# A change to a kernel

A Trainium2 kernel in Tile. Each change is traced through the code before it is run; then its result is given, and at the end why.

## The inputs

From the reference program:

~~~python
kernel_name = 'mk_decoder_postln_d4_seqx_r8_b645d0'
~~~

The reference program's inputs, by name, type and shape:

~~~text
x: float32 [4, 512, 128]
ctx_1024: float32 [4, 154, 128]
mask_BxSxS2_ik1: int32 [4, 512, 154]
mask_Bx1xSxS2_bk1: bool [4, 1, 512, 154]
L0_attn_Wq: float32 [128, 128]
L0_attn_bq: float32 [128]
L0_attn_Wk: float32 [128, 128]
L0_attn_bk: float32 [128]
L0_attn_Wv: float32 [128, 128]
L0_attn_bv: float32 [128]
L0_attn_Wo: float32 [128, 128]
L0_attn_bo: float32 [128]
L0_xattn_Wq: float32 [128, 128]
L0_xattn_bq: float32 [128]
L0_xattn_Wk: float32 [128, 128]
L0_xattn_bk: float32 [128]
L0_xattn_Wv: float32 [128, 128]
L0_xattn_bv: float32 [128]
L0_xattn_gamma: float32 [128]
L0_xattn_beta: float32 [128]
L0_ffn_w1_w: float32 [512, 128]
L0_ffn_w1_s: float32 [512]
L0_ffn_w2_w: float32 [512, 128]
L0_ffn_w2_s: float32 [512]
L0_ffn_h1_w: float32 [512, 512]
L0_ffn_h1_s: float32 [512]
L0_ffn_h2_w: float32 [512, 512]
L0_ffn_h2_s: float32 [512]
L0_ffn_w3_w: float32 [128, 512]
L0_ffn_w3_s: float32 [128]
L1_attn_W_in: float32 [128, 512]
L1_attn_conv_w: float32 [256, 4]
L1_attn_conv_b: float32 [256]
L1_attn_W_x: float32 [256, 40]
L1_attn_W_dt: float32 [8, 256]
L1_attn_b_dt: float32 [256]
L1_attn_A_log: float32 [256, 16]
L1_attn_D: float32 [256]
L1_attn_W_out: float32 [256, 128]
L1_xattn_Wq: float32 [128, 128]
L1_xattn_bq: float32 [128]
L1_xattn_Wk: float32 [128, 128]
L1_xattn_bk: float32 [128]
L1_xattn_Wv: float32 [128, 128]
L1_xattn_bv: float32 [128]
L1_xattn_Wo: float32 [128, 128]
L1_xattn_bo: float32 [128]
L1_ffn_w_q: float32 [128, 512]
L1_ffn_w_k: float32 [128, 512]
L1_ffn_w_gate: float32 [128, 64]
L1_ffn_value_experts: float32 [8, 8, 128, 64]
L1_ffn_output_experts: float32 [8, 8, 64, 128]
L2_attn_w_q: float32 [128, 1024]
L2_attn_w_kv: float32 [128, 1024]
L2_attn_w_o: float32 [1024, 128]
L2_attn_k_weights: float32 [1, 16, 1, 64]
L2_xattn_Wq: float32 [128, 128]
L2_xattn_bq: float32 [128]
L2_xattn_Wk: float32 [128, 128]
L2_xattn_bk: float32 [128]
L2_xattn_Wv: float32 [128, 128]
L2_xattn_bv: float32 [128]
L2_xattn_Wo: float32 [128, 128]
L2_xattn_bo: float32 [128]
L2_ffn_dw_kernel: float32 [128, 1, 3]
L2_ffn_dw_bias: float32 [128]
L2_ffn_pw_w: float32 [128, 128]
L2_ffn_pw_b: float32 [128]
L2_ffn_router_w: float32 [8, 128]
L2_ffn_router_b: float32 [8]
L2_ffn_expert_w: float32 [8, 128, 128]
L2_ffn_expert_b: float32 [8, 128]
L2_ffn_out_w: float32 [128, 128]
L2_ffn_out_b: float32 [128]
L2_ffn_norm_w: float32 [128]
L2_ffn_ff_down_w: float32 [32, 128]
L2_ffn_ff_down_b: float32 [32]
L2_ffn_ff_up_w: float32 [128, 32]
L2_ffn_ff_up_b: float32 [128]
L3_attn_W_down: float32 [128, 128]
L3_attn_tokeys: float32 [16, 8, 8]
L3_attn_toqueries: float32 [16, 8, 8]
L3_attn_tovalues: float32 [16, 8, 8]
L3_attn_W_unify: float32 [128, 128]
L3_attn_b_unify: float32 [128]
L3_xattn_Wq: float32 [128, 128]
L3_xattn_Wk: float32 [128, 128]
L3_xattn_Wv: float32 [128, 128]
L3_xattn_Wo: float32 [128, 128]
L3_ffn_shared_gate: float32 [128, 352]
L3_ffn_shared_up: float32 [128, 352]
L3_ffn_shared_down: float32 [352, 128]
L3_ffn_routed_gate: float32 [7, 128, 352]
L3_ffn_routed_up: float32 [7, 128, 352]
L3_ffn_routed_down: float32 [7, 352, 128]
L3_ffn_Wr: float32 [128, 7]
L3_ffn_routing_bias: float32 [7]
~~~

## The kernel

This version passes the check below. Parts that the changes do not touch are left out, as marked.

~~~python
from contextlib import ExitStack
import numpy as np
import concourse.bass as bass
import concourse.tile as tile
from concourse import mybir
from concourse._compat import with_exitstack
from concourse.masks import make_causal_mask, make_identity
F32 = mybir.dt.float32
BF16 = mybir.dt.bfloat16
U8 = mybir.dt.uint8
I32 = mybir.dt.int32
# ... lines 12 to 17 stand in the diff
H, DK = 16, 8
KC = 154
KR = KC - P
WMAX = {True: 9344, False: 3136}
MASKED = -float(2**100)
LAYERS = [
    "L0_attn", "L0_xattn", "L0_ffn",
    "L1_attn", "L1_xattn", "L1_ffn",
    "L2_attn", "L2_xattn", "L2_ffn",
    "L3_attn", "L3_xattn", "L3_ffn",
# ... lines 28 to 41 left out
def _heads(w):
# ... lines 43 to 45 left out
    out[..., :DK] = w.reshape(n, 4, 4, DK)
# ... lines 47 to 61 left out
def _layer_params(name, p):
    if name == "L0_attn":
        cos, sin = _rope_tables()
        return dict(
            cos=cos, sin=sin,
            wq=_heads(p["Wq"].T), wk=_heads(p["Wk"].T), bq=_head_bias(p["bq"]), bk=_head_bias(p["bk"], 1.0),
            wv=p["Wv"].T, bv=_rows(p["bv"]), wo=p["Wo"].T, bo=_rows(p["bo"]),
# ... lines 69 to 97 left out
        return dict(wq=p["w_q"], wk=p["w_k"], wg=p["w_gate"], ve=ve, oe=oe)
    if name == "L2_attn":
        return dict(wq=p["w_q"], wkv=p["w_kv"], kw=_cols(p["k_weights"]), wo=_fold(p["w_o"]))
    if name == "L2_ffn":
        return dict(
# ... lines 103 to 109 left out
    if name == "L3_attn":
        return dict(
            wd=p["W_down"], wq=_heads(_block_diag(p["toqueries"])), wk=_heads(_block_diag(p["tokeys"])),
            bk=_head_bias(np.zeros(P, np.float32), 1.0),
            wv=_block_diag(p["tovalues"]), wo=p["W_unify"], bo=_rows(p["b_unify"]),
        )
    if name == "L3_ffn":
# ... lines 117 to 121 left out
        dn = full.reshape(8, 3, P, P).transpose(2, 0, 1, 3).reshape(P, -1)
        return dict(wr=p["Wr"], rb=_rows(p["routing_bias"]), gate=gate, up=up, dn=dn)
    raise KeyError(name)
@with_exitstack
def decoder_kernel(ctx: ExitStack, tc: tile.TileContext, x, ctxT, mask1, mask3, packs, offsets, out, layers):
    nc = tc.nc
    PSUM = bass.MemoryType.PSUM
    const = ctx.enter_context(tc.tile_pool(name="const", bufs=1))
# ... lines 130 to 144 stand in the diff
    weights = {}
    def load_weights(i):
        name = layers[i]
        n = packs[name].shape[1]
        large = name.endswith("ffn")
        w = wpool.tile([P, WMAX[large]], F32, tag=f"w{large}", name=f"w_{name}", bufs=1 if large else 2)
        for at in range(0, n, 2048):
            to = min(n, at + 2048)
            nc.sync.dma_start(w[:, at:to], packs[name][:, at:to])
        weights[name] = {k: w[:, a : a + m] for k, (a, m) in offsets[name].items()}
    load_weights(0)
    ctx_sb = const.tile([P, B, KC], F32, name="ctx_sb")
    nc.scalar.dma_start(ctx_sb, ctxT.rearrange("b d k -> d b k"))
    mk3 = const.tile([P, B * NT, KC], U8, name="mk3")
    nc.scalar.dma_start(mk3, mask3.rearrange("b o (t p) k -> p (b o t) k", p=P))
    mk1 = const.tile([P, B * NT, KC], U8, name="mk1")
    ident = const.tile([P, P], F32, name="ident")
    make_identity(nc, ident)
# ... lines 163 to 173 left out
    with tc.tile_pool(name="mask_raw", bufs=1) as mp:
        raw = mp.tile([P, B * NT, KC], I32, name="raw")
        nc.scalar.dma_start(raw, mask1.rearrange("b (t p) k -> p (b t) k", p=P))
        nc.vector.tensor_scalar(mk1, raw, 0.0, None, ALU.is_equal)
    identb = const.tile([P, P], BF16, name="identb")
    nc.vector.tensor_copy(identb, ident)
    diag = const.tile([P, 4], F32, name="diag")
# ... lines 181 to 189 left out
    nmbuf = []
# ... lines 191 to 194 left out
    state = {"x": xres, "xT": None}
    turn = [0]
    def evacuate(dst, src):
        turn[0] ^= 1
        if turn[0]:
            nc.scalar.copy(dst, src)
        else:
            nc.vector.tensor_copy(dst, src)
    def ln_stats(ys, n, tag):
        mv = small.tile([P, n, 2], F32, tag=f"mv{tag}", name=f"mv{tag}")
        for t in range(n):
            st = small.tile([P, 6], F32, tag="st", name="st")
            nc.vector.bn_stats(st, ys[:, t, :])
            nc.vector.bn_aggr(mv[:, t, :], st)
# ... lines 209 to 212 left out
    def normed(dst, ys, n, tag):
        mv, rs = ln_stats(ys, n, tag)
        for t in range(n):
            nc.vector.tensor_scalar(
                dst[:, t, :], ys[:, t, :], mv[:, t, 0:1], rs[:, t : t + 1], ALU.subtract, ALU.mult
            )
    def transposed4(dst, src):
        pt = psum_t("pt4")
        for t in range(NT):
            nc.tensor.transpose(pt[:, t * P : (t + 1) * P], src[:, t, :], ident)
        evacuate(dst, pt)
    def finish(b, ys, new, last):
        xs = new["x"][:, b * NT : (b + 1) * NT, :]
        normed(xs, ys, NT, "f")
        if last:
            nc.sync.dma_start(out[b].rearrange("(t p) d -> p t d", p=P), xs)
        else:
# ... lines 230 to 297 stand in the diff
        ptv = pt.rearrange("p (t g k) -> p t g k", t=NT, g=4)
        rec = small.tile([P, NT, 4], F32, tag="rec", name="rec")
        nc.vector.reciprocal(rec, ptv[:, :, :, DK])
# ... lines 301 to 387 stand in the diff
            sin = w["sin"].rearrange("p (t d) -> p t d", t=NT)
            half = D // 2
# ... lines 390 to 415 stand in the diff
            bqs = scaled_bias(w, scale, pool)
            kls, v2s = [], []
            for i in range(2):
                kl = pool.tile([P, 4, 4, 32], F32, name=f"kl{i}", bufs=1)
                nc.gpsimd.memset(kl, 0.0)
                kls.append(kl)
                v2 = pool.tile([P, 4, 4, 32], F32, name=f"v2{i}", bufs=1)
                nc.gpsimd.memset(v2, 0.0)
                nc.gpsimd.tensor_copy(
# ... lines 425 to 570 stand in the diff
                    m["zt"][:, j, :].rearrange("p (s d) -> p s d", d=DK), ot[:, :, :DK],
                    rec[:, :, None].to_broadcast([P, 16, DK]), ALU.mult,
                )
# ... lines 574 to 587 stand in the diff
        cross_attention(w, new, last, DK ** -0.5, mask=mk1)
    def l2_xattn(w, new, last):
        cross_attention(w, new, last, DK ** -0.5)
    def l3_xattn(w, new, last):
        cross_attention(w, new, last, DK ** -0.5, mask=mk3)
    def causal_pair(qt, c, qT, kT, v1, o, ap):
        n = (qt + 1) * P
        sc = psum2("scc")
        for r in range(2):
            rows = slice(64 * r, 64 * r + 64)
            nc.tensor.matmul(
                sc[:, r, :n], lhsT=qT[rows, c, qt * P : n], rhs=kT[rows, c, :n], start=True, stop=True
            )
        nc.vector.tensor_tensor(
            sc[:, :, qt * P : n], sc[:, :, qt * P : n], cmask[:, None, :].to_broadcast([P, 2, P]), ALU.add
        )
        nm = small.tile([P, 2], F32, tag="nm", name="nm")
        nc.vector.tensor_reduce(nm, sc[:, :, :n], AX.X, ALU.max, negate=True)
        pr = ap.tile([P, 2, S], F32, tag="pr", name="pr")
        for r in range(2):
            nc.scalar.activation(pr[:, r, :n], sc[:, r, :n], AF.Exp, bias=nm[:, r : r + 1])
        av = psum_a("avc")
        for r in range(2):
            pt = psum_t("ptc")
            for kt in range(qt + 1):
                nc.tensor.transpose(pt[:, kt * P : (kt + 1) * P], pr[:, r, kt * P : (kt + 1) * P], ident)
            pT = ap.tile([P, NT, P], F32, tag="pT", name="pT")
            evacuate(pT.rearrange("p t q -> p (t q)")[:, :n], pt[:, :n])
            for kt in range(qt + 1):
                nc.tensor.matmul(
                    av[:, r * 65 : r * 65 + 65], lhsT=pT[:, kt, :], rhs=v1[:, kt, 2 * c + r, :],
# ... lines 619 to 633 left out
    def l1_ffn(w, new, last):
        NH, NE, DH = 8, 8, 64
        with tc.tile_pool(name="sha", bufs=1) as pool, tc.tile_pool(name="shb", bufs=2) as ap:
            for b in range(B):
                src = state["xT"][:, b, :]
                qT = pool.tile([P, 4, S], F32, tag="qT", name="qT")
                kT = pool.tile([P, 4, S], F32, tag="kT", name="kT")
# ... lines 641 to 660 left out
                for t in range(NT):
                    for c in range(NH // 2):
# ... lines 663 to 669 left out
                        tmp = ap.tile([P, 2, DH, NE], F32, tag="vtmp", name="vtmp")
# ... lines 671 to 675 left out
                ys = pool.tile([P, NT, D], F32, tag="ys", name="ys", bufs=1)
# ... lines 677 to 706 left out
    def l2_attn(w, new, last):
        NH, DH, NC = 16, 64, 8
        with tc.tile_pool(name="kva", bufs=1) as pool, tc.tile_pool(name="kvb", bufs=2) as ap:
# ... lines 710 to 713 left out
                qT = pool.tile([P, NC, S], F32, tag="qT", name="qT")
                kT = pool.tile([P, NC, S], F32, tag="kT", name="kT")
# ... lines 716 to 719 left out
                        nc.tensor.matmul(ps[:, r, :], lhsT=w["wq"][:, c * P : (c + 1) * P], rhs=src, start=True, stop=True)
# ... lines 721 to 738 left out
                ys = pool.tile([P, NT, D], F32, tag="ys", name="ys", bufs=1)
# ... lines 740 to 750 left out
                    oT = ap.tile([P, NC, P], F32, tag="oT", name="oT")
# ... lines 752 to 761 left out
        with tc.tile_pool(name="tern", bufs=2) as pool:
# ... lines 763 to 798 left out
                ys = pool.tile([P, NT, D], F32, tag="ys", name="ys")
# ... lines 800 to 804 left out
    def l2_ffn(w, new, last):
        NE, HID = 8, 32
        with tc.tile_pool(name="moe", bufs=2) as pool:
# ... lines 808 to 820 left out
                x1 = pool.tile([P, NT, D], F32, tag="x1", name="x1")
# ... lines 822 to 900 left out
                ys = pool.tile([P, NT, D], F32, tag="ys", name="ys")
                nc.vector.tensor_tensor(ys, pu.rearrange("p (t d) -> p t d", t=NT), xb, ALU.add)
                finish(b, ys, new, last)
    def l3_ffn(w, new, last):
        NE, HID = 8, 352
        with tc.tile_pool(name="rtd", bufs=2) as pool:
# ... lines 907 to 933 left out
                ys = pool.tile([P, NT, D], F32, tag="ys", name="ys")
# ... lines 935 to 963 left out
    def l1_attn(w, new, last):
        NS, R, NQ = 16, 8, 2
        with tc.tile_pool(name="ssa", bufs=1) as one, tc.tile_pool(name="ssb", bufs=2) as pool:
# ... lines 967 to 973 left out
            for b in range(B):
# ... lines 975 to 989 left out
                    nc.vector.tensor_scalar(cv[:, c, :], xi[:, c, :], cw[:, c, 3:4], w["cb"][:, c : c + 1], ALU.mult, ALU.add)
# ... lines 991 to 998 left out
                xd = pool.tile([R + 2 * NS, S], F32, tag="xd", name="xd")
                evacuate(xd, px[: R + 2 * NS, :])
                pd = psum2("pdt")
# ... lines 1002 to 1005 left out
                for c in range(2):
                    bias = w["bdt"][:, c : c + 1]
# ... lines 1008 to 1025 left out
                for n0 in range(0, NS, NQ):
# ... lines 1027 to 1044 left out
                    for i in range(NQ):
                        n = n0 + i
                        pc = psum_t("pc")
                        nc.tensor.matmul(
                            pc, lhsT=ident[: R + 2 * NS, R + NS + n : R + NS + n + 1].to_broadcast([R + 2 * NS, P]),
                            rhs=xd, start=True, stop=True,
                        )
                        for c in range(2):
                            nc.vector.tensor_tensor(hh[c][:, i, :], hh[c][:, i, :], pc, ALU.mult)
                            nc.tensor.matmul(
                                acc[:, c, :], lhsT=ident, rhs=hh[c][:, i, :], start=(n == 0), stop=(n == NS - 1)
# ... lines 1056 to 1061 left out
                yp = psum_a("yps")
                for t in range(NT):
                    for c in range(2):
                        nc.tensor.matmul(
                            yp[:, t * P : (t + 1) * P], lhsT=yt[:, c, t * P : (t + 1) * P], rhs=wout[:, c, :],
                            start=(c == 0), stop=(c == 1),
                        )
                ys = pool.tile([P, NT, D], F32, tag="ys", name="ys", bufs=1)
                nc.vector.tensor_tensor(
                    ys, yp.rearrange("p (t d) -> p t d", t=NT), state["x"][:, b * NT : (b + 1) * NT, :], ALU.add
                )
                finish(b, ys, new, last)
    run = dict(
        L0_attn=l0_attn, L0_xattn=l0_xattn, L0_ffn=l0_ffn, L1_attn=l1_attn, L1_xattn=l1_xattn, L1_ffn=l1_ffn,
        L2_attn=l2_attn, L2_xattn=l2_xattn, L2_ffn=l2_ffn, L3_attn=l3_attn, L3_xattn=l3_xattn, L3_ffn=l3_ffn,
# ... lines 1077 to 1084 stand in the diff
            load_weights(i + 1)
# ... lines 1086 to 1092 stand in the diff
    from concourse.bass_utils import run_bass_kernel_spmd
    arrays = {
        "in_x": np.ascontiguousarray(inputs["x"]),
        "in_ctxT": np.ascontiguousarray(np.asarray(inputs["ctx_1024"]).transpose(0, 2, 1)),
        "in_mask1": np.ascontiguousarray(inputs["mask_BxSxS2_ik1"]),
        "in_mask3": np.ascontiguousarray(inputs["mask_Bx1xSxS2_bk1"]),
    }
    offsets = {}
    for name in LAYERS:
        p = {k[len(name) + 1 :]: np.asarray(v) for k, v in inputs.items() if k.startswith(name + "_")}
        parts = _layer_params(name, p)
        at, offsets[name] = 0, {}
        for k, v in parts.items():
            offsets[name][k] = (at, v.shape[1])
            at += v.shape[1]
        arrays[f"in_{name}"] = np.ascontiguousarray(np.concatenate(list(parts.values()), axis=1))
# ... lines 1109 to 1112 left out
    out = nc.dram_tensor("out_0", (B, S, D), F32, kind="ExternalOutput").ap()
# ... lines 1114 to 1120 left out
~~~

## The check

Each version is built for the chip and then run in the instruction-level simulator with its race detector on. The run must end, and the outputs must be finite and agree with the reference within bounds. A version can fail by a data race, a semaphore race, a deadlock, NaN or inf, wrong values, a read of memory that it has not written, or a refusal by the build. The simulator fills memory that was never written with NaN and refuses most reads of bytes that still belong to an earlier tile. Tile gives a tile its slot at its first write; tiles of one tag take their slots in the order in which the code first writes them, while other ready work may be reordered; a deadlock over slots is found when the kernel is built.

## Change 1, to the kernel above

~~~diff
--- before.py
+++ after.py
@@ -12,6 +12,7 @@
 AF = mybir.ActivationFunctionType
 ALU = mybir.AluOpType
 AX = mybir.AxisListType
+PE, ACT, DVE = mybir.EngineType.PE, mybir.EngineType.Activation, mybir.EngineType.DVE
 P = 128
 B, S, D = 4, 512, 128
 NT = S // P
@@ -130,15 +131,24 @@
     wpool = ctx.enter_context(tc.tile_pool(name="wpool", bufs=2))
     xpool = ctx.enter_context(tc.tile_pool(name="xpool", bufs=2))
     small = ctx.enter_context(tc.tile_pool(name="small", bufs=6))
-    ps_s = ctx.enter_context(tc.tile_pool(name="ps_s", bufs=3, space=PSUM))
-    ps_a = ctx.enter_context(tc.tile_pool(name="ps_a", bufs=2, space=PSUM))
+    bank = {}
     def psum2(name):
-        return ps_s.tile([P, 2, 512], F32, tag="s", name=name)
+        return bank["s"].tile([P, 2, 512], F32, tag="s", name=name)
     def psum_t(name):
-        return ps_s.tile([P, 512], F32, tag="s", name=name)
+        return bank["t"].tile([P, 512], F32, tag=bank["t_tag"], name=name)
     def psum_a(name):
-        return ps_a.tile([P, 512], F32, tag="a", name=name)
-    psum_v = psum_a
+        return bank["a"].tile([P, 512], F32, tag="a", name=name)
+    def psum_v(name):
+        return bank["v"].tile([P, 512], F32, tag="v", name=name)
+    def psum_pools(attention, stack):
+        def pool(name, bufs):
+            return stack.enter_context(tc.tile_pool(name=name, bufs=bufs, space=PSUM))
+        if attention:
+            bank.update(s=pool("ps_s", 2), a=pool("ps_t", 3), v=pool("ps_v", 1), t_tag="a")
+            bank["t"] = bank["a"]
+        else:
+            bank.update(s=pool("ps_s", 3), a=pool("ps_a", 2), t_tag="s")
+            bank["t"] = bank["s"]
     xres = xpool.tile([P, B * NT, D], F32, tag="x", name="x_in")
     for b in range(B):
         nc.sync.dma_start(xres[:, b * NT : (b + 1) * NT, :], x[b].rearrange("(t p) d -> p t d", p=P))
@@ -230,68 +240,33 @@
             transposed4(new["xT"][:, b, :], xs)
     def with_bias(b, rows, pool):
         xs = state["x"][:, b * NT : (b + 1) * NT, :]
-        xb = pool.tile([P, NT, D], F32, tag="xb", name="xb")
+        xb = pool.tile([P, NT, D], F32, tag="xb", name="xb", bufs=1)
         nc.gpsimd.tensor_tensor(xb, xs, rows[:, None, :].to_broadcast([P, NT, D]), ALU.add)
         return xb
-    SLOTS = DK + 1
-    def project_heads(dst, w, rhs, n, bias, scale):
-        for jj in range(2):
-            ps = psum2("ps_proj")
-            for r in range(2):
-                j = 2 * jj + r
-                nc.tensor.matmul(ps[:, r, :n], lhsT=w[:, j * P : (j + 1) * P], rhs=rhs, start=True, stop=True)
-            for r in range(2):
-                j = 2 * jj + r
-                if bias is None:
-                    nc.scalar.activation(dst[:, j, :], ps[:, r, :n], AF.Copy, scale=scale)
-                else:
-                    nc.scalar.activation(
-                        dst[:, j, :], ps[:, r, :n], AF.Identity, scale=scale, bias=bias[:, j : j + 1]
-                    )
+    ALL_ROWS = 32
+    def project_heads(dst, w, rhs, n, bias, scale, j):
+        pj = psum_a("ps_proj")
+        nc.tensor.matmul(pj[:, :n], lhsT=w[:, j * P : (j + 1) * P], rhs=rhs, start=True, stop=True)
+        if bias is None:
+            nc.scalar.activation(dst[:, j, :], pj[:, :n], AF.Copy, scale=scale)
+        else:
+            nc.scalar.activation(dst[:, j, :], pj[:, :n], AF.Identity, scale=scale, bias=bias[:, j : j + 1])
     def scaled_bias(w, scale, pool):
         if "bq" not in w:
             return None
         t = pool.tile([P, 4], F32, name="bqs", bufs=1)
         nc.vector.tensor_scalar(t, w["bq"], scale, None, ALU.mult)
         return t
-    def pipelined(prepare, first, link, second, end):
-        units = [(b, j) for b in range(B) for j in range(4)]
-        made = {}
-        def begin(b, j):
-            if b not in made:
-                made[b] = prepare(b)
-        begin(*units[0])
-        for piece in first(made[0], 0, 0):
-            piece()
-        link(made[0], 0, 0, 0)
-        for n, (b, j) in enumerate(units):
-            seconds = list(second(made[b], b, j))
-            firsts = []
-            if n + 1 < len(units):
-                nb, nj = units[n + 1]
-                begin(nb, nj)
-                firsts = list(first(made[nb], n + 1, nj))
-            total = max(len(seconds), len(firsts))
-            done = 0
-            for i in range(total):
-                upto = min(len(firsts), (i + 2) * len(firsts) // total + 1)
-                while done < upto:
-                    firsts[done]()
-                    done += 1
-                if done == len(firsts) and firsts:
-                    link(made[nb], n + 1, nb, nj)
-                    firsts, done = [], 0
-                if i < len(seconds):
-                    seconds[i]()
-            end(made[b], b, j)
     def link_maxima(nm, qT, j):
         pm = psum_a("pmx")
         for qt in range(NT):
             nc.tensor.transpose(pm[:, qt * P : (qt + 1) * P], nm[:, qt].rearrange("p g k -> p (g k)"), ident)
         nc.vector.tensor_tensor(qT[:, j, :], qT[:, j, :], pm, ALU.add)
-    def divided(av, o, j, ap):
+    def copied(av, ap):
         avs = ap.tile([P, S], F32, tag="avs", name="avs", bufs=2)
         nc.scalar.copy(avs, av)
+        return avs
+    def divided(avs, o, j):
         pt = psum_a("pto")
         for qt in range(NT):
             nc.tensor.transpose(pt[:, qt * P : (qt + 1) * P], avs[:, qt * P : (qt + 1) * P], ident)
@@ -301,87 +276,148 @@
         nc.vector.tensor_tensor(
             o[:, :, 4 * j : 4 * j + 4, :], ptv[:, :, :, :DK], rec[:, :, :, None].to_broadcast([P, NT, 4, DK]), ALU.mult
         )
-    def project_out(ys, o, wo, add, ap):
-        oT = ap.tile([P, S], F32, tag="oT", name="oT", bufs=2)
-        pt = psum_a("ptO")
-        for t in range(NT):
-            nc.tensor.transpose(pt[:, t * P : (t + 1) * P], o[:, t].rearrange("p h d -> p (h d)"), ident)
-        nc.scalar.copy(oT, pt)
-        yp = psum_a("yp")
-        for t in range(NT):
-            nc.tensor.matmul(
-                yp[:, t * P : (t + 1) * P], lhsT=oT[:, t * P : (t + 1) * P], rhs=wo, start=True, stop=True
-            )
-        nc.vector.tensor_tensor(ys, yp.rearrange("p (t d) -> p t d", t=NT), add, ALU.add)
+    def out_pieces(b, o, w, pool, ap, new, last):
+        oT = ap.tile([P, S], F32, tag="oT", name="oT", bufs=1)
+        ys = pool.tile([P, NT, D], F32, tag="ys", name="ys", bufs=1)
+        xb, state_x = [], state["x"]
+        def turn_over():
+            pt = psum_a("ptO")
+            for t in range(NT):
+                nc.tensor.transpose(pt[:, t * P : (t + 1) * P], o[:, t].rearrange("p h d -> p (h d)"), ident)
+            nc.scalar.copy(oT, pt)
+            if "bo" in w:
+                xb.append(with_bias(b, w["bo"], pool))
+            else:
+                xb.append(state_x[:, b * NT : (b + 1) * NT, :])
+        def times():
+            yp = psum_a("yp")
+            for t in range(NT):
+                nc.tensor.matmul(
+                    yp[:, t * P : (t + 1) * P], lhsT=oT[:, t * P : (t + 1) * P], rhs=w["wo"], start=True, stop=True
+                )
+            nc.vector.tensor_tensor(ys, yp.rearrange("p (t d) -> p t d", t=NT), xb[0], ALU.add)
+        return [turn_over, times] + finish_pieces(b, ys, new, last)
+    def finish_pieces(b, ys, new, last):
+        xs = new["x"][:, b * NT : (b + 1) * NT, :]
+        def norm():
+            normed(xs, ys, NT, "f")
+            if last:
+                nc.sync.dma_start(out[b].rearrange("(t p) d -> p t d", p=P), xs)
+        def turn_over():
+            if not last:
+                transposed4(new["xT"][:, b, :], xs)
+        return [norm, turn_over]
+    class Agenda(dict):
+        def add(self, step, pieces):
+            for f in pieces:
+                self.setdefault(step, []).append(f)
+                step += 1
+        def run(self, step):
+            for f in self.pop(step, []):
+                f()
     def self_attention(w, source, q_scale, k_scale, pool, ap, new, last):
+        LEAD, LAG = 5, 2
         bqs = scaled_bias(w, q_scale, pool)
+        made = {}
+        agenda = Agenda()
         def prepare(b):
-            src = source(b)
-            m = {
+            src, pieces = source(b)
+            m = made[b] = {
                 "qT": pool.tile([P, 4, S], F32, tag="qT", name="qT"),
                 "kT": pool.tile([P, 4, S], F32, tag="kT", name="kT"),
                 "v": vbuf[b % 2],
                 "o": pool.tile([P, NT, H, DK], F32, tag="o", name="o"),
             }
-            project_heads(m["qT"], w["wq"], src, S, bqs, q_scale)
-            project_heads(m["kT"], w["wk"], src, S, w["bk"], k_scale)
-            pv = psum_a("pv")
-            for kt in range(NT):
+            def values():
+                pv = psum_a("pv")
+                for kt in range(NT):
+                    nc.tensor.matmul(
+                        pv[:, kt * P : (kt + 1) * P], lhsT=src[:, kt * P : (kt + 1) * P], rhs=w["wv"],
+                        start=True, stop=True,
+                    )
+                pvv = pv.rearrange("p (t h d) -> p t h d", t=NT, h=H)
+                if "bv" in w:
+                    bv = w["bv"].rearrange("p (h d) -> p h d", h=H)[:, None, :, :].to_broadcast([P, NT, H, DK])
+                    nc.vector.tensor_tensor(m["v"][:, :, :, :DK], pvv, bv, ALU.add)
+                else:
+                    nc.vector.tensor_copy(m["v"][:, :, :, :DK], pvv)
+            for j in range(4):
+                pieces.append(lambda j=j: project_heads(m["qT"], w["wq"], src, S, bqs, q_scale, j))
+                pieces.append(lambda j=j: project_heads(m["kT"], w["wk"], src, S, w["bk"], k_scale, j))
+            return pieces + [values]
+        def first(a, gp):
+            n, qt = divmod(a, NT)
+            b, j = divmod(n, 4)
+            m, nm = made[b], nmbuf[n % 3]
+            sc = psum2("sc")
+            for r in range(2):
+                at = 32 * (2 * gp + r)
                 nc.tensor.matmul(
-                    pv[:, kt * P : (kt + 1) * P], lhsT=src[:, kt * P : (kt + 1) * P], rhs=w["wv"], start=True, stop=True
-                )
-            pvv = pv.rearrange("p (t h d) -> p t h d", t=NT, h=H)
-            if "bv" in w:
-                bv = w["bv"].rearrange("p (h d) -> p h d", h=H)[:, None, :, :].to_broadcast([P, NT, H, DK])
-                nc.vector.tensor_tensor(m["v"][:, :, :, :DK], pvv, bv, ALU.add)
-            else:
-                nc.vector.tensor_copy(m["v"][:, :, :, :DK], pvv)
-            m["xb"] = with_bias(b, w["bo"], pool)
-            return m
-        def first(m, n, j):
-            nm = nmbuf[n % 3]
-            for qt in range(NT):
-                for gp in (1, 0):
-                    def piece(qt=qt, gp=gp):
-                        sc = psum2("sc")
-                        for r in range(2):
-                            at = 32 * (2 * gp + r)
-                            nc.tensor.matmul(
-                                sc[:, r, :], lhsT=m["qT"][at : at + SLOTS, j, qt * P : (qt + 1) * P],
-                                rhs=m["kT"][at : at + SLOTS, j, :], start=True, stop=True,
-                            )
-                        nc.vector.tensor_reduce(nm[:, qt, 2 * gp : 2 * gp + 2, DK], sc, AX.X, ALU.max, negate=True)
-                    yield piece
-        def link(m, n, b, j):
-            link_maxima(nmbuf[n % 3], m["qT"], j)
-        def second(m, b, j):
-            m["av"] = av = psum_v("av")
-            for kt in range(NT):
-                for gp in range(2):
-                    def piece(kt=kt, gp=gp):
-                        st = psum2("st")
-                        for r in range(2):
-                            at = 32 * (2 * gp + r)
-                            nc.tensor.matmul(
-                                st[:, r, :], lhsT=m["kT"][at : at + SLOTS, j, kt * P : (kt + 1) * P],
-                                rhs=m["qT"][at : at + SLOTS, j, :], start=True, stop=True,
-                            )
-                        pT = ap.tile([P, 2, S], F32, tag="pT", name="pT")
-                        nc.scalar.activation(pT, st, AF.Exp)
-                        for r in range(2):
-                            g = 2 * gp + r
-                            nc.tensor.matmul(
-                                av[32 * g : 32 * g + 32, :], lhsT=m["v"][:, kt, 4 * j + g, :], rhs=pT[:, r, :],
-                                start=(kt == 0), stop=(kt == NT - 1), skip_group_check=True,
-                            )
-                    yield piece
-        def end(m, b, j):
-            divided(m["av"], m["o"], j, ap)
-            if j == 3:
-                ys = pool.tile([P, NT, D], F32, tag="ys", name="ys")
-                project_out(ys, m["o"], w["wo"], m["xb"], ap)
-                finish(b, ys, new, last)
-        pipelined(prepare, first, link, second, end)
+                    sc[:, r, :], lhsT=m["qT"][at : at + ALL_ROWS, j, qt * P : (qt + 1) * P],
+                    rhs=m["kT"][at : at + ALL_ROWS, j, :], start=True, stop=True,
+                )
+            return lambda: nc.vector.tensor_reduce(
+                nm[:, qt, 2 * gp : 2 * gp + 2, DK], sc, AX.X, ALU.max, negate=True
+            )
+        weights_of = {}
+        def second(s, gp):
+            n, kt = divmod(s, NT)
+            b, j = divmod(n, 4)
+            m = made[b]
+            sts = []
+            for r in range(2):
+                at = 32 * (2 * gp + r)
+                st = psum_a("st")
+                nc.tensor.matmul(
+                    st, lhsT=m["kT"][at : at + ALL_ROWS, j, kt * P : (kt + 1) * P],
+                    rhs=m["qT"][at : at + ALL_ROWS, j, :], start=True, stop=True,
+                )
+                sts.append(st)
+            def exps():
+                for r, st in enumerate(sts):
+                    pT = ap.tile([P, S], F32, tag="pT", name="pT", bufs=12)
+                    nc.scalar.activation(pT, st, AF.Exp)
+                    weights_of[s, 2 * gp + r] = pT
+            return exps
+        def sums(s):
+            n, kt = divmod(s, NT)
+            b, j = divmod(n, 4)
+            m = made[b]
+            if kt == 0:
+                m["av"] = psum_v("av")
+            for g in range(4):
+                nc.tensor.matmul(
+                    m["av"][32 * g : 32 * g + 32, :], lhsT=m["v"][:, kt, 4 * j + g, :], rhs=weights_of.pop((s, g)),
+                    start=(kt == 0), stop=(kt == NT - 1), skip_group_check=True,
+                )
+            if kt == NT - 1:
+                avs = copied(m["av"], ap)
+                at = s + LAG + 1
+                agenda.add(at, [lambda: divided(avs, m["o"], j)])
+                if j == 3:
+                    agenda.add(at + 2, out_pieces(b, m["o"], w, pool, ap, new, last))
+        for f in prepare(0):
+            f()
+        steps = 16 * B
+        for s in range(-LEAD, steps + LAG + 9):
+            a, v = s + LEAD, s - LAG
+            if a % 16 == 5 and a // 16 + 1 < B:
+                agenda.add(s, prepare(a // 16 + 1))
+            for h in range(2):
+                red = first(a, h) if a < steps else None
+                exps = second(s, 1 - h) if 0 <= s < steps else None
+                if red:
+                    red()
+                if exps:
+                    exps()
+                if h == 0:
+                    if 0 <= v < steps:
+                        sums(v)
+                    if a >= NT and a % NT == 0 and a <= steps:
+                        n = a // NT - 1
+                        link_maxima(nmbuf[n % 3], made[n // 4]["qT"], n % 4)
+                    agenda.run(s)
+        assert not agenda
     def l0_attn(w, new, last):
         with tc.tile_pool(name="l0a", bufs=2) as pool, tc.tile_pool(name="l0b", bufs=3) as ap:
             cos = w["cos"].rearrange("p (t d) -> p t d", t=NT)
@@ -390,26 +426,27 @@
             def source(b):
                 xs = state["x"][:, b * NT : (b + 1) * NT, :]
                 x1, x2 = xs[:, :, :half], xs[:, :, half:]
-                rx = pool.tile([P, NT, D], F32, tag="rx", name="rx")
-                tmp = pool.tile([P, 2, NT, half], F32, tag="tmp", name="tmp")
-                nc.vector.tensor_tensor(rx[:, :, :half], x1, cos, ALU.mult)
-                nc.vector.tensor_tensor(rx[:, :, half:], x1, sin, ALU.mult)
-                nc.gpsimd.tensor_tensor(tmp[:, 0], x2, sin, ALU.mult)
-                nc.gpsimd.tensor_tensor(tmp[:, 1], x2, cos, ALU.mult)
-                nc.vector.tensor_tensor(rx[:, :, :half], rx[:, :, :half], tmp[:, 0], ALU.subtract)
-                nc.vector.tensor_tensor(rx[:, :, half:], rx[:, :, half:], tmp[:, 1], ALU.add)
-                rxT = pool.tile([P, S], F32, tag="rxT", name="rxT")
-                transposed4(rxT, rx)
-                return rxT
+                rx = pool.tile([P, NT, D], F32, tag="rx", name="rx", bufs=1)
+                rxT = pool.tile([P, S], F32, tag="rxT", name="rxT", bufs=1)
+                def turned():
+                    tmp = pool.tile([P, 2, NT, half], F32, tag="tmp", name="tmp", bufs=1)
+                    nc.gpsimd.tensor_tensor(rx[:, :, :half], x1, cos, ALU.mult)
+                    nc.gpsimd.tensor_tensor(rx[:, :, half:], x1, sin, ALU.mult)
+                    nc.gpsimd.tensor_tensor(tmp[:, 0], x2, sin, ALU.mult)
+                    nc.gpsimd.tensor_tensor(tmp[:, 1], x2, cos, ALU.mult)
+                    nc.gpsimd.tensor_tensor(rx[:, :, :half], rx[:, :, :half], tmp[:, 0], ALU.subtract)
+                    nc.gpsimd.tensor_tensor(rx[:, :, half:], rx[:, :, half:], tmp[:, 1], ALU.add)
+                return rxT, [turned, lambda: transposed4(rxT, rx)]
             self_attention(w, source, DK ** -0.5, 1.0, pool, ap, new, last)
     def l3_attn(w, new, last):
         with tc.tile_pool(name="l3a", bufs=2) as pool, tc.tile_pool(name="l3b", bufs=3) as ap:
             def source(b):
-                ps = psum_a("xd")
-                nc.tensor.matmul(ps, lhsT=w["wd"], rhs=state["xT"][:, b, :], start=True, stop=True)
-                xd = pool.tile([P, S], F32, tag="xd", name="xd")
-                evacuate(xd, ps)
-                return xd
+                xd = pool.tile([P, S], F32, tag="xd", name="xd", bufs=1)
+                def down():
+                    pd = psum_a("xd")
+                    nc.tensor.matmul(pd, lhsT=w["wd"], rhs=state["xT"][:, b, :], start=True, stop=True)
+                    evacuate(xd, pd)
+                return xd, [down]
             self_attention(w, source, DK ** -0.25, DK ** -0.25, pool, ap, new, last)
     def cross_attention(w, new, last, scale, mask=None, shuffled=False):
         with tc.tile_pool(name="xa", bufs=2) as pool, tc.tile_pool(name="xb", bufs=3) as ap:
@@ -425,146 +462,158 @@
                     v2[:, :, :, DK], diagl[:, None, :].to_broadcast([P, 4, 4]),
                 )
                 v2s.append(v2)
-            if mask is not None:
-                mq = pool.tile([P, B * NT, KC], BF16, name="mq", bufs=1)
-                nc.vector.tensor_scalar(mq, mask, 0.0, MASKED, ALU.not_equal, ALU.mult)
-                ml = pool.tile([P, NT, 4, 32], BF16, name="ml", bufs=1)
+            made = {}
+            agenda = Agenda()
+            units = 4 * B
+            def masks(b):
+                bt = slice(b * NT, (b + 1) * NT)
+                mq = pool.tile([P, NT, KC], BF16, tag="mq", name="mq")
+                nc.vector.tensor_scalar(mq, mask[:, bt, :], 0.0, MASKED, ALU.not_equal, ALU.mult)
+                ml = pool.tile([P, NT, 4, 32], BF16, tag="ml", name="ml")
                 nc.gpsimd.memset(ml, 0.0)
-                mT = pool.tile([P, B, S], BF16, name="mT", bufs=1)
-                mlT = pool.tile([P, B, S], BF16, name="mlT", bufs=1)
-                for b in range(B):
-                    bt = slice(b * NT, (b + 1) * NT)
-                    nc.vector.tensor_copy(ml[:, :, :, :KR], mq[:, bt, None, P:].to_broadcast([P, NT, 4, KR]))
-                    for dst, of in ((mT, lambda t: mq[:, b * NT + t, :P]), (mlT, lambda t: ml[:, t].rearrange("p g k -> p (g k)"))):
-                        pt = ps_a.tile([P, S], BF16, tag="a", name="ptm")
-                        for t in range(NT):
-                            nc.tensor.transpose(pt[:, t * P : (t + 1) * P], of(t), identb)
-                        evacuate(dst[:, b, :], pt)
+                nc.gpsimd.tensor_copy(ml[:, :, :, :KR], mq[:, :, None, P:].to_broadcast([P, NT, 4, KR]))
+                mT = pool.tile([P, S], BF16, tag="mT", name="mT")
+                mlT = pool.tile([P, S], BF16, tag="mlT", name="mlT")
+                made[b].update(mq=mq, mT=mT, mlT=mlT)
+                def turn_over(dst, of):
+                    pt = bank["a"].tile([P, S], BF16, tag="a", name="ptm")
+                    for t in range(NT):
+                        nc.tensor.transpose(pt[:, t * P : (t + 1) * P], of(t), identb)
+                    evacuate(dst, pt)
+                return [
+                    lambda: turn_over(mT, lambda t: mq[:, t, :P]),
+                    lambda: turn_over(mlT, lambda t: ml[:, t].rearrange("p g k -> p (g k)")),
+                ]
             def prepare(b):
                 src = state["xT"][:, b, :]
                 cb = ctx_sb[:, b, :]
-                m = {
+                m = made[b] = {
                     "qT": pool.tile([P, 4, S], F32, tag="qT", name="qT"),
                     "kT": pool.tile([P, 4, KC], F32, tag="kT", name="kT"),
                     "kl": kls[b % 2], "v": vbuf[b % 2], "v2": v2s[b % 2],
                 }
-                project_heads(m["kT"], w["wk"], cb, KC, w["bk"], 1.0)
-                nc.vector.tensor_tensor(
-                    m["kl"][:, :, :, :KR], m["kT"][:, :, None, P:].to_broadcast([P, 4, 4, KR]),
-                    diag[:, None, :, None].to_broadcast([P, 4, 4, KR]), ALU.mult,
-                )
-                project_heads(m["qT"], w["wq"], src, S, bqs, scale)
-                pv = psum_a("pvx")
-                nc.tensor.matmul(pv[:, :P], lhsT=cb[:, :P], rhs=w["wv"], start=True, stop=True)
-                for g in range(4):
-                    nc.tensor.matmul(
-                        pv[32 * g : 32 * g + KR, P : 2 * P], lhsT=cb[:, P:KC], rhs=w["wv"], start=True, stop=True,
-                        skip_group_check=True,
-                    )
-                pm = pv[:, :P].rearrange("p (h d) -> p h d", d=DK)
-                if "bv" in w:
-                    nc.vector.tensor_tensor(m["v"][:, 0, :, :DK], pm, w["bv"].rearrange("p (h d) -> p h d", d=DK), ALU.add)
-                else:
-                    nc.vector.tensor_copy(m["v"][:, 0, :, :DK], pm)
-                for g in range(4):
-                    rows = slice(32 * g, 32 * g + KR)
-                    of = pv[rows, P : 2 * P].rearrange("p (j g d) -> p j g d", g=4, d=DK)[:, :, g, :]
-                    to = m["v2"][rows, :, g, :DK]
-                    if "bv" in w:
-                        bv = w["bv"][rows, :].rearrange("p (j g d) -> p j g d", g=4, d=DK)[:, :, g, :]
-                        nc.vector.tensor_tensor(to, of, bv, ALU.add)
-                    else:
-                        nc.vector.tensor_copy(to, of)
                 if shuffled:
                     m["zt"] = pool.tile([P, NT, D], F32, tag="zt", name="zt")
                 else:
                     m["o"] = pool.tile([P, NT, H, DK], F32, tag="o", name="o")
-                    if "bo" in w:
-                        m["xb"] = with_bias(b, w["bo"], pool)
+                def keys():
+                    for j in range(4):
+                        project_heads(m["kT"], w["wk"], cb, KC, w["bk"], 1.0, j)
+                    nc.gpsimd.tensor_tensor(
+                        m["kl"][:, :, :, :KR], m["kT"][:, :, None, P:].to_broadcast([P, 4, 4, KR]),
+                        diag[:, None, :, None].to_broadcast([P, 4, 4, KR]), ALU.mult,
+                    )
+                def queries(jj):
+                    for j in (2 * jj, 2 * jj + 1):
+                        project_heads(m["qT"], w["wq"], src, S, bqs, scale, j)
+                def values():
+                    pv = psum_a("pvx")
+                    nc.tensor.matmul(pv[:, :P], lhsT=cb[:, :P], rhs=w["wv"], start=True, stop=True)
+                    for g in range(4):
+                        nc.tensor.matmul(
+                            pv[32 * g : 32 * g + KR, P : 2 * P], lhsT=cb[:, P:KC], rhs=w["wv"], start=True, stop=True,
+                            skip_group_check=True,
+                        )
+                    pm = pv[:, :P].rearrange("p (h d) -> p h d", d=DK)
+                    if "bv" in w:
+                        nc.vector.tensor_tensor(m["v"][:, 0, :, :DK], pm, w["bv"].rearrange("p (h d) -> p h d", d=DK), ALU.add)
                     else:
-                        m["xb"] = state["x"][:, b * NT : (b + 1) * NT, :]
-                return m
-            def first(m, n, j):
-                nm = nmbuf[n % 3]
-                b = n // 4
-                for qp in range(2):
-                    for gp in (1, 0):
-                        def piece(qp=qp, gp=gp):
-                            sc = psum2("scx")
-                            scv = sc[:, :, : 2 * KC].rearrange("p r (i k) -> p r i k", k=KC)
-                            if mask is not None:
-                                t = b * NT + 2 * qp
-                                for r in range(2):
-                                    nc.tensor.matmul(
-                                        scv[:, r], lhsT=identb, rhs=mq[:, t : t + 2, :], start=True, stop=False,
-                                        skip_group_check=True,
-                                    )
-                            for i in range(2):
-                                qt = 2 * qp + i
-                                for r in range(2):
-                                    at = 32 * (2 * gp + r)
-                                    nc.tensor.matmul(
-                                        scv[:, r, i, :], lhsT=m["qT"][at : at + SLOTS, j, qt * P : (qt + 1) * P],
-                                        rhs=m["kT"][at : at + SLOTS, j, :], start=(mask is None), stop=True,
-                                        skip_group_check=True,
-                                    )
-                            nc.vector.tensor_reduce(
-                                nm[:, 2 * qp : 2 * qp + 2, 2 * gp : 2 * gp + 2, DK].rearrange("p i r -> p r i"),
-                                scv, AX.X, ALU.max, negate=True,
+                        nc.vector.tensor_copy(m["v"][:, 0, :, :DK], pm)
+                    for g in range(4):
+                        rows = slice(32 * g, 32 * g + KR)
+                        of = pv[rows, P : 2 * P].rearrange("p (j g d) -> p j g d", g=4, d=DK)[:, :, g, :]
+                        to = m["v2"][rows, :, g, :DK]
+                        if "bv" in w:
+                            bv = w["bv"][rows, :].rearrange("p (j g d) -> p j g d", g=4, d=DK)[:, :, g, :]
+                            nc.vector.tensor_tensor(to, of, bv, ALU.add)
+                        else:
+                            nc.vector.tensor_copy(to, of)
+                more = masks(b) if mask is not None else []
+                pieces = [keys, lambda: queries(0), lambda: queries(1), values]
+                if more:
+                    pieces[0] = lambda: (more[0](), keys())
+                    pieces[3] = lambda: (more[1](), values())
+                return pieces
+            def first(n, qp):
+                b, j = divmod(n, 4)
+                m, nm = made[b], nmbuf[n % 3]
+                scs = []
+                for gp in range(2):
+                    sc = psum2("scx")
+                    scs.append(sc[:, :, : 2 * KC].rearrange("p r (i k) -> p r i k", k=KC))
+                if mask is not None:
+                    for scv in scs:
+                        for r in range(2):
+                            nc.tensor.matmul(
+                                scv[:, r], lhsT=identb, rhs=m["mq"][:, 2 * qp : 2 * qp + 2, :], start=True, stop=False,
+                                skip_group_check=True,
                             )
-                        yield piece
-            def link(m, n, b, j):
-                link_maxima(nmbuf[n % 3], m["qT"], j)
-            def second(m, b, j):
-                m["av"] = av = psum_v("avx")
-                def left():
-                    sl = psum_a("sl")
-                    if mask is not None:
-                        nc.tensor.matmul(sl, lhsT=identb, rhs=mlT[:, b, :], start=True, stop=False, skip_group_check=True)
+                for i in range(2):
+                    qt = 2 * qp + i
+                    for g in range(4):
+                        nc.tensor.matmul(
+                            scs[g // 2][:, g % 2, i, :],
+                            lhsT=m["qT"][32 * g : 32 * g + ALL_ROWS, j, qt * P : (qt + 1) * P],
+                            rhs=m["kT"][32 * g : 32 * g + ALL_ROWS, j, :], start=(mask is None), stop=True,
+                            skip_group_check=True,
+                        )
+                for gp in range(2):
+                    nc.vector.tensor_reduce(
+                        nm[:, 2 * qp : 2 * qp + 2, 2 * gp : 2 * gp + 2, DK].rearrange("p i r -> p r i"),
+                        scs[gp], AX.X, ALU.max, negate=True,
+                    )
+            weights_of = {}
+            def second(n, gp):
+                b, j = divmod(n, 4)
+                m = made[b]
+                sts = [psum_a("stx") for r in range(2)]
+                if mask is not None:
+                    for st in sts:
+                        nc.tensor.matmul(st, lhsT=identb, rhs=m["mT"], start=True, stop=False, skip_group_check=True)
+                for r, st in enumerate(sts):
+                    at = 32 * (2 * gp + r)
                     nc.tensor.matmul(
-                        sl, lhsT=m["kl"][:, j].rearrange("p g k -> p (g k)"), rhs=m["qT"][:, j, :],
+                        st, lhsT=m["kT"][at : at + ALL_ROWS, j, :P], rhs=m["qT"][at : at + ALL_ROWS, j, :],
                         start=(mask is None), stop=True, skip_group_check=True,
                     )
-                    pL = ap.tile([P, S], F32, tag="pL", name="pL", bufs=2)
-                    nc.scalar.activation(pL, sl, AF.Exp)
+                for r, st in enumerate(sts):
+                    pT = ap.tile([P, S], F32, tag="pTx", name="pTx", bufs=8)
+                    nc.scalar.activation(pT, st, AF.Exp)
+                    weights_of[n, 2 * gp + r] = pT
+            def left(n):
+                b, j = divmod(n, 4)
+                m = made[b]
+                sl = psum_a("sl")
+                if mask is not None:
+                    nc.tensor.matmul(sl, lhsT=identb, rhs=m["mlT"], start=True, stop=False, skip_group_check=True)
+                nc.tensor.matmul(
+                    sl, lhsT=m["kl"][:, j].rearrange("p g k -> p (g k)"), rhs=m["qT"][:, j, :],
+                    start=(mask is None), stop=True, skip_group_check=True,
+                )
+                pL = ap.tile([P, S], F32, tag="pL", name="pL", bufs=2)
+                nc.scalar.activation(pL, sl, AF.Exp)
+                weights_of[n, 4] = pL
+            def sums(n):
+                b, j = divmod(n, 4)
+                m = made[b]
+                av = psum_v("avx")
+                nc.tensor.matmul(
+                    av, lhsT=m["v2"][:, j].rearrange("p g k -> p (g k)"), rhs=weights_of.pop((n, 4)),
+                    start=True, stop=False, skip_group_check=True,
+                )
+                for g in range(4):
                     nc.tensor.matmul(
-                        av, lhsT=m["v2"][:, j].rearrange("p g k -> p (g k)"), rhs=pL, start=True, stop=False,
-                        skip_group_check=True,
-                    )
-                yield left
-                for gp in range(2):
-                    def piece(gp=gp):
-                        st = psum2("stx")
-                        if mask is not None:
-                            for r in range(2):
-                                nc.tensor.matmul(
-                                    st[:, r, :], lhsT=identb, rhs=mT[:, b, :], start=True, stop=False, skip_group_check=True
-                                )
-                        for r in range(2):
-                            at = 32 * (2 * gp + r)
-                            nc.tensor.matmul(
-                                st[:, r, :], lhsT=m["kT"][at : at + SLOTS, j, :P], rhs=m["qT"][at : at + SLOTS, j, :],
-                                start=(mask is None), stop=True, skip_group_check=True,
-                            )
-                        pT = ap.tile([P, 2, S], F32, tag="pTx", name="pTx")
-                        nc.scalar.activation(pT, st, AF.Exp)
-                        for r in range(2):
-                            g = 2 * gp + r
-                            nc.tensor.matmul(
-                                av[32 * g : 32 * g + 32, :], lhsT=m["v"][:, 0, 4 * j + g, :], rhs=pT[:, r, :],
-                                start=False, stop=True, skip_group_check=True,
-                            )
-                    yield piece
-            def end(m, b, j):
+                        av[32 * g : 32 * g + 32, :], lhsT=m["v"][:, 0, 4 * j + g, :], rhs=weights_of.pop((n, g)),
+                        start=False, stop=True, skip_group_check=True,
+                    )
                 if not shuffled:
-                    divided(m["av"], m["o"], j, ap)
+                    avs = copied(av, ap)
+                    agenda.add(n + 2, [lambda: divided(avs, m["o"], j)])
                     if j == 3:
-                        ys = pool.tile([P, NT, D], F32, tag="ys", name="ys")
-                        project_out(ys, m["o"], w["wo"], m["xb"], ap)
-                        finish(b, ys, new, last)
+                        agenda.add(n + 3, out_pieces(b, m["o"], w, pool, ap, new, last))
                     return
                 ot = ap.tile([P, 16, 32], F32, tag="ot", name="ot", bufs=2)
-                nc.vector.transpose(ot.rearrange("p s k -> p (s k)"), m["av"].rearrange("p (q s) -> p s q", s=16))
+                nc.vector.transpose(ot.rearrange("p s k -> p (s k)"), av.rearrange("p (q s) -> p s q", s=16))
                 rec = small.tile([P, 16], F32, tag="recx", name="recx")
                 nc.vector.reciprocal(rec, ot[:, :, DK])
                 nc.vector.tensor_tensor(
@@ -574,14 +623,35 @@
                 if j == 3:
                     zt = m["zt"]
                     xs = state["x"][:, b * NT : (b + 1) * NT, :]
-                    nc.gpsimd.tensor_tensor(zt, zt, xs, ALU.add)
                     ys = pool.tile([P, NT, D], F32, tag="ys", name="ys")
-                    normed(ys, zt, NT, "i")
-                    nc.gpsimd.tensor_tensor(ys, ys, w["gamma"][:, None, :].to_broadcast([P, NT, D]), ALU.mult)
-                    nc.gpsimd.tensor_tensor(ys, ys, w["beta"][:, None, :].to_broadcast([P, NT, D]), ALU.add)
-                    nc.gpsimd.tensor_tensor(ys, ys, xs, ALU.add)
-                    finish(b, ys, new, last)
-            pipelined(prepare, first, link, second, end)
+                    def inner():
+                        nc.gpsimd.tensor_tensor(zt, zt, xs, ALU.add)
+                        normed(ys, zt, NT, "i")
+                        nc.gpsimd.tensor_tensor(ys, ys, w["gamma"][:, None, :].to_broadcast([P, NT, D]), ALU.mult)
+                        nc.gpsimd.tensor_tensor(ys, ys, w["beta"][:, None, :].to_broadcast([P, NT, D]), ALU.add)
+                        nc.gpsimd.tensor_tensor(ys, ys, xs, ALU.add)
+                    agenda.add(n + 2, [inner] + finish_pieces(b, ys, new, last))
+            for f in prepare(0):
+                f()
+            for n in range(-2, units + 7):
+                a = n + 2
+                if a % 4 == 0 and a // 4 + 1 < B and a >= 0:
+                    agenda.add(n, prepare(a // 4 + 1))
+                if a < units:
+                    first(a, 0)
+                if 0 <= n < units:
+                    second(n, 1)
+                    left(n)
+                if 0 <= n - 1 < units:
+                    sums(n - 1)
+                if a < units:
+                    first(a, 1)
+                if 0 <= n < units:
+                    second(n, 0)
+                if 0 <= n + 1 < units:
+                    link_maxima(nmbuf[(n + 1) % 3], made[(n + 1) // 4]["qT"], (n + 1) % 4)
+                agenda.run(n)
+            assert not agenda
     def l0_xattn(w, new, last):
         cross_attention(w, new, last, 1.0, shuffled=True)
     def l1_xattn(w, new, last):
@@ -1077,8 +1147,10 @@
     )
     if layers[0] != "L0_attn":
         state["xT"] = xpool.tile([P, B, S], F32, tag="xT", name="xT_in")
-        for b in range(B):
-            transposed4(state["xT"][:, b, :], state["x"][:, b * NT : (b + 1) * NT, :])
+        with ExitStack() as stack:
+            psum_pools(False, stack)
+            for b in range(B):
+                transposed4(state["xT"][:, b, :], state["x"][:, b * NT : (b + 1) * NT, :])
     for i, name in enumerate(layers):
         last = i == len(layers) - 1
         if not last:
@@ -1086,7 +1158,12 @@
         new = {"x": xpool.tile([P, B * NT, D], F32, tag="x", name=f"x{i}"), "xT": None}
         if not last:
             new["xT"] = xpool.tile([P, B, S], F32, tag="xT", name=f"xT{i}")
-        run[name](weights[name], new, last)
+        attention = name.endswith("xattn") or name in ("L0_attn", "L3_attn")
+        with ExitStack() as stack:
+            psum_pools(attention, stack)
+            if attention:
+                stack.enter_context(tc.manual_schedule(engines={PE, ACT, DVE}))
+            run[name](weights[name], new, last)
         state["x"], state["xT"] = new["x"], new["xT"]
 def kernel(**inputs):
     import concourse.bacc as bacc
~~~

### Trace

1. Hunks in order.
- Names `PE, ACT, DVE` are added.
- PSUM: the two fixed pools become per-layer pools. Attention layers get `ps_s` with 2 tiles of 2 banks, `ps_t` with 3 of 1, `ps_v` with 1 of 1. Other layers get 3 of 2 banks and 2 of 1.
- `with_bias`: tag `xb` drops to one slot.
- `project_heads`: one head group per call, in tag `a`. `SLOTS` (9 rows) becomes `ALL_ROWS` (32).
- `pipelined` goes; `Agenda`, `out_pieces`, `finish_pieces` and `copied` arrive.
- `self_attention`: step loop with LEAD 5, LAG 2, `pT` in 12 slots.
- `l0_attn`/`l3_attn`: sources become deferred pieces, `rx`, `rxT`, `tmp`, `xd` in one slot.
- `cross_attention`: masks per batch, `first`/`second`/`left`/`sums` per unit, a new loop over `n`.
- Driver: `psum_pools` per layer, and `tc.manual_schedule(engines={PE, ACT, DVE})` for attention layers.

2. PSUM space. Attention: 2*2 + 3 + 1 = 8 banks. Otherwise: 3*2 + 2 = 8 banks. PSUM has 8 banks, so both fit. `bank["v"]` is not renewed for non-attention layers; the printed callers of `psum_v` are attention only, and the left-out bodies cannot be checked.

3. 32-row operands. Do rows 9..31 hold defined numbers? `project_heads` writes all 128 rows of `qT` and `kT`. `_heads` fills `out[..., :DK]` of an array whose creation is not printed. The old `left` piece already contracted all 128 rows of `qT`, so its rows had to be finite. `lhsT` starts at 32g with K=32, a legal row tile. In the self-attention `first`, r=0 and r=1 write different banks of `sc`, so different row tiles do not share a bank.

4. Self-attention, preparation. `prepare(1)` is added at a=5, s=0; L0 has 2+8+1=11 pieces, steps 0..10. Unit 4 starts at a=16, s=11, after them. `prepare(2)` is added at s=16, and its first `qT` write is step 18. The last reader of batch 0's `qT`/`kT` is `second(15)` at step 15, so the two slots are free in time. `values` for batch 2 runs at step 26, and `sums(15)` read `vbuf[0]` at step 17. This part holds.

5. Self-attention, units. Maxima of unit 0 end at a=3. `link_maxima` runs at a=4 (s=-1), and `second(0)` at s=0. `pT`: at step s before `sums(s-2)`, 4+4+2=10 tiles live out of 12. `av` in one slot: `copied` at kt=3 is emitted before the next kt=0. Last `v`=63 is at s=65, `divided` at 66, out pieces at 68..71; the range ends at 74, so the assert sees an empty dictionary. The st pair takes 2 of 3 `a` slots, and its exps are emitted before the next pair. No cycle is visible here.

6. Cross-attention, how far ahead does preparation run? The loop has `a = n + 2` and `if a % 4 == 0 and a // 4 + 1 < B and a >= 0: agenda.add(n, prepare(a // 4 + 1))`.
- n=-2: a=0, `prepare(1)`, pieces at -2,-1,0,1. `first` of unit 4 comes at n=2. Fine.
- n=2: a=4, `prepare(2)`, pieces `keys` at 2, `queries(0)` at 3, `queries(1)` at 4, `values` at 5.
- n=6: a=8, `prepare(3)`, `keys` at 6.

Batch 0 owns units 0..3, and `second(3, ...)` runs in iteration n=3.

7. Is batch 0's `kT` dead at iteration 2? The pool is `tc.tile_pool(name="xa", bufs=2)` and `kT` has no own `bufs`, so there are two slots: batch 0 and batch 1 hold them. `agenda.run(2)` runs `keys`, whose `project_heads(m["kT"], ...)` makes the first write of the third `kT`. That write needs batch 0's slot. Batch 0's readers include `lhsT=m["kT"][at : at + ALL_ROWS, j, :P]` in `second(3, 1)` and `second(3, 0)`, emitted in iteration 3, after `keys`. So the slot's release depends on code that comes later.

8. Can the later matmuls overtake? The layer is inside `manual_schedule(engines={PE, ACT, DVE})`; by its name and arguments it keeps the code order on those engines. On ACT the next instruction is the `activation` into the third `kT`, stuck for a slot. On PE, `keys` issues four projection matmuls into tag `a`, which has 3 slots. `pj` for j=0,1,2 fill them; j=3 needs the first one evacuated, and that evacuation is the stuck activation. PE never gets to iteration 3's `st` matmuls. Cycle: ACT's `kT` write waits for PE's `second(3)`; PE's order puts `pj` 3 before it; `pj` 3 waits for ACT.

9. Could reordering by Tile save it? Were order free, `second(3)` needs `a` slots too, and tiles of one tag are first written in code order, so the `st` tiles still follow all four `pj`. The cycle stands with or without the manual order. It occurs in L0_xattn, the first cross layer, with no mask involved.

10. `qT`: `queries(0)` for batch 2 is at the end of n=3, after `second(3)` and `left(3)`; free. `vbuf[0]`: `values` at n=5, `sums(3)` at n=4; free. So only the first piece is too early.

11. Other data touched by that first piece. `kls[b % 2]` is a persistent tile: `keys` of batch 2 overwrites `kls[0]` at n=2, while `left(3)` reads `m["kl"]` for batch 0 at n=3. That would be wrong remainder scores for unit 3. With a mask, `more[0]()` writes the third `mT` at n=2 while `second(3)` still reads the first: the same slot trouble again. `mq` is written at the start of n=2, and its batch 0 readers ended at a=3, n=1; fine. `mlT` is written at n=5; fine.

12. Tail of the cross loop. Unit 15: `sums` at n=16, inside `sums` n=15, so `divided` at 17, out pieces 18..21; the range ends at 22. The shuffled form uses 17..19. No leftovers.

13. Weighing. The slot cycle on `kT` in step 8 is certain on every schedule and is met while the kernel is scheduled at build time. The stale `kl` read would give wrong values, but only in a run, which is never reached. Less certain are the left-out users of PSUM pools and the SBUF total, which cannot be formed. The forecast is a deadlock over slots in the first cross-attention layer.

Verdict before the run: it deadlocks (chance of passing: 4 in 100).

### Result

The version deadlocked.

~~~text
DeadlockException: Deadlock detected!
Tile w_L1_ffn_5875 (needed by I-5876, InstDMACopy from kernel.py::163) is waiting for a slot of tag 'wTrue' of pool 'wpool' (bufs=1); all of that tag's slots are held by w_L0_ffn_2583.
Tile w_L1_xattn_4444 (needed by I-4445, InstDMACopy from kernel.py::163) is waiting for a slot of tag 'wFalse' of pool 'wpool' (bufs=2); all of that tag's slots are held by w_L0_xattn_130, w_L1_attn_3960.
Tile kT_2862 (needed by I-2927, InstActivation from kernel.py::253) is waiting for a slot of tag 'kT' (without tag= or offset=, a tile's tag is its name) of pool 'xa' (bufs=2); all of that tag's slots are held by kT_2619, kT_2658.
Tile ps_proj_2934 (needed by I-2935, InstMatmult from kernel.py::249) is waiting for a slot of tag 'a' of pool 'ps_t' (bufs=3); all of that tag's slots are held by ps_proj_2925, ps_proj_2928, ps_proj_2931.
If the tiles on a line above must be live at the same time, raise bufs= for their tag or give some of them another tag.
  line 1192, in kernel: with tile.TileContext(nc) as tc:
~~~

## Trying a fix

Steps 7 and 8: `kT_2862` is the third `kT`, its slots held by `kT_2619` and `kT_2658`; `ps_proj_2934` is the blocked fourth projection. The `wpool` lines follow from that stall. Starting each later preparation one iteration later also cures step 11's `kl` and `mT` hazards.

~~~diff
--- before.py
+++ after.py
@@ -636,5 +636,5 @@
             for n in range(-2, units + 7):
                 a = n + 2
-                if a % 4 == 0 and a // 4 + 1 < B and a >= 0:
+                if a % 4 == 1 and a // 4 + 1 < B:
                     agenda.add(n, prepare(a // 4 + 1))
                 if a < units:
~~~

Batch 2's `keys` now follows `second(3, 0)` and `left(3)` at n=3. Its pieces run at 3, 4, 5 and 6; `first(8, 0)` comes at 6 and needs only `keys` and `queries(0)`, `first(10, 0)` at 8 needs `queries(1)`, and `sums(8)` at 9 needs `values`. Batches 1 and 3 keep the same distances. The remaining risk is a fault in layers not yet scheduled, including left-out callers of the changed pools; passing is likelier than not. Chance of passing: 85 in 100.

The patched version passed the check.

The run confirms that `a % 4 == 1` builds and passes the check; the patched version was not run on a chip. It cures the fault and gives up one iteration of preparation lead. The forecast's "needs only `keys` and `queries(0)`" is false in masked layers: `first(8, 0)` also reads `m["mq"]`, which `prepare(2)` writes at n=3. A third `kT` slot is another place, but `kls` would need a third tile too and, in masked layers, `mT` a third slot.

## Why change 1 failed

The deciding rule comes from the stated check: tiles of one tag are first written in code order, so a tile whose slot is freed by a later reader must not stand in front of what that reader needs.

Before the change, `pipelined` called `begin(nb, nj)` one unit ahead. Batch 2 was prepared at n=7, after all of batch 0's `second` pieces, so its `kT` and `kl` were both dead by then.

On a chip. The build stops while the instructions are being ordered, so no program exists and nothing reaches a chip.

The trace in hindsight. The forecast of a deadlock was right, by the real cause. Steps 6 to 8 decided it and hold. Step 8 guessed the effect of `manual_schedule` from its name; step 9 argues the cycle without it, which no run tested. Step 3 rested on unprinted lines of `_heads`, and step 2 left unseen callers open; the patched version, which keeps those lines, settles both for the simulator. The second fault in step 11, `kls[0]` overwritten before `left(3)`, was not run. The patched version lacks it: `keys` of batch 2 and, with a mask, the third `mT` write come at the end of n=3, after `second(3, 0)` and `left(3)`.

To carry over. When preparation of a later batch is moved into numbered steps of a software pipeline, compare the step of its first write to each rotating or persistent buffer with the step of the last read by the batch that used that slot before. Where both fall in one step, compare their order in the code. Then count the shared PSUM tag's slots that this preparation takes before that last read.
